# A change to a kernel

A Trainium2 kernel in raw Bass. Each change is traced through the code before it is run; then its result is given, and at the end why.

## The inputs

From the reference program:

~~~python
kernel_name = 'mk_conv_attn_hybrid_d2_conv_nhwc768_r4_42ea50'
~~~

The reference program's inputs, by name, type and shape:

~~~text
x: float32 [8, 16, 16, 192]
L0_conv_n1_w: float32 [192]
L0_conv_n1_b: float32 [192]
L0_conv_qkv_w: float32 [192, 576]
L0_conv_qkv_b: float32 [576]
L0_conv_proj_w: float32 [192, 192]
L0_conv_proj_b: float32 [192]
L0_conv_rel_pos_h: float32 [27, 16]
L0_conv_rel_pos_w: float32 [27, 16]
L0_conv_n2_w: float32 [192]
L0_conv_n2_b: float32 [192]
L0_conv_lin1_w: float32 [192, 768]
L0_conv_lin1_b: float32 [768]
L0_conv_lin2_w: float32 [768, 192]
L0_conv_lin2_b: float32 [192]
L1_attn_W_qkv: float32 [192, 576]
L1_attn_b_qkv: float32 [576]
L1_attn_W_out: float32 [192, 192]
L1_attn_b_out: float32 [192]
L1_ffn_phi: float32 [4, 256, 192]
L1_ffn_w1: float32 [4, 192, 768]
L1_ffn_b1: float32 [4, 768]
L1_ffn_w2: float32 [4, 768, 192]
L1_ffn_b2: float32 [4, 192]
~~~

## The kernel

This version passes the check below. Parts that the changes do not touch are left out, as marked.

~~~python
from contextlib import ExitStack
import concourse.bass as bass
from concourse import mybir
P = 128
F32 = mybir.dt.float32
F32R = mybir.dt.float32r
BF16 = mybir.dt.bfloat16
ALU = mybir.AluOpType
ACT = mybir.ActivationFunctionType
AX = mybir.AxisListType
B, H, W, D = 8, 16, 16, 192
T = H * W
TT = T // P
PAIRS = B // 2
NT = 2 * TT
N = NT * P
R1 = D - P
MLP = 4 * D
MC = MLP // P
WS, NH, HD = 14, 12, 16
G, HG = 3, 4
# ... lines 22 to 34 left out
AH, AD = 3, 64
NE, NS = 4, 256
ST = NE * NS // P
CQ, CK, CV = 0, G * P, 2 * G * P
CL1 = CV + D
CA = CL1 + MLP
CAV = CA + 3 * P
CPHI = CA + 3 * D
# ... lines 43 to 55 left out
def build(nc, x, xe, wall0, wall1, rel, wp, w2a, w2e, bias_cols, bias_rows, b2r, c_ident, c_keys,
          c_border, c_mask, out):
    with ExitStack() as ctx:
        def sb(name, shape, dt=F32):
            return ctx.enter_context(nc.sbuf_tensor(name, shape, dt))
        def sem(name):
            return ctx.enter_context(nc.semaphore(name))
        xres = sb("xres", [P, B * TT, D])
        ws = sb("ws", [P, 4, CW1], F32R)
        with nc.sbuf_tensor("room", [P, 4 * (WALL - CW1)], F32) as room:
            pass
        wx = sb("wx", [P, 4, WALL - CW1], F32R)
        xs = sb("xs", [P, 3, N + P + 4 * QT], F32R)
        ident = sb("ident", [P, P])
        wproj = sb("wproj", [P, 2, 2, D])
        bcol = sb("bcol", [P, 48])
        brow = sb("brow", [P, 2, D])
        stage = sb("stage", [P, 2, CHUNK])
        st6 = sb("st6", [P, NT + 1, 6])
        mv = sb("mv", [P, NT + 1, 2])
        rstd = sb("rstd", [P, NT + 1])
        mhalf = sb("mhalf", [P, NT + 1])
        xn = sb("xn", [P, NT + 1, 256])
        xt = sb("xt", [P, 2, N + P])
        nm = sb("nm", [P, 2, HG])
        rs = sb("rs", [P, 2, HG])
        cnm = nm.rearrange("p a b -> p (a b)").rearrange("p (a b) -> p a b", b=2)
        AREA = 16640
        area = sb("area", [P, AREA])
        ps = ctx.enter_context(nc.psum_tensor("ps", [P, 8, 512], F32))
        def views(spec):
            got, at = [], 0
            for shape in spec:
                size = 1
                for n in shape:
                    size *= n
                v = area[:, at:at + size]
                if len(shape) == 2:
                    v = v.rearrange("p (a b) -> p a b", b=shape[1])
                elif len(shape) == 3:
                    v = v.rearrange("p (a b c) -> p a b c", b=shape[1], c=shape[2])
                elif len(shape) == 4:
                    v = v.rearrange("p (a b c d) -> p a b c d", b=shape[1], c=shape[2], d=shape[3])
                got.append(v)
                at += size
            assert at <= AREA, at
            return got
        (qs, qb, ka, kae, pp, pt, xedge) = views([
            (2 * HP, T), (2 * HP, EREAL), (HP, 2, T), (HP, 2, EKEYS), (2, 2 * UH, EKEYS), (2, 2, 512), (D,)])
        ve = room[:, 0:NT * HP * VB].rearrange("p (t a c) -> p t a c", a=HP, c=VB)
        vee = room[:, NT * HP * VB:(NT + 3) * HP * VB].rearrange("p (t a c) -> p t a c", a=HP, c=VB)
        den = room[:, (NT + 3) * HP * VB:(NT + 3) * HP * VB + 2 * N].rearrange("p (u n) -> p u n", u=2)
        at = (NT + 3) * HP * VB + 2 * N
        relt = room[:, at:at + 2 * W * P].rearrange("p (a b) -> p a b", b=P)
        first = pp.rearrange("p a b c -> p (a b c)")[:, 0:2 * QKV].rearrange("p (k c) -> p k c", k=2)
        kc, kec = pt[:, 0, 1, 0:T], pt[:, 1, 0, 0:EKEYS]
# ... lines 112 to 124 stand in the diff
        ld_x, ld_w, ld_c, ld_l2, ld_w2, ld_p, ld_e, ld_q, ld_r = (
            sem(n) for n in ("ld_x", "ld_w", "ld_c", "ld_l2", "ld_w2", "ld_p", "ld_e", "ld_q", "ld_r"))
        setup_dve, setup_pool, setup_act, dve_own, pool_own = (
            sem(n) for n in ("setup_dve", "setup_pool", "setup_act", "dve_own", "pool_own"))
        w_split, q_hi, q_lo = (
            sem(n) for n in ("w_split", "q_hi", "q_lo"))
        ln_mv, ln_rstd, ln_xn, ln_tr, ln_tr_e, ln_xt, ln_xt_e, ln_hi, ln_split = (
            sem(n) for n in ("ln_mv", "ln_rstd", "ln_xn", "ln_tr", "ln_tr_e", "ln_xt", "ln_xt_e", "ln_hi", "ln_split"))
        a_q, a_k, a_v, a_qraw, a_ka, a_kb, a_ve, a_kae, a_rel, a_qa = (
            sem(n) for n in ("a_q", "a_k", "a_v", "a_qraw", "a_ka", "a_kb", "a_ve", "a_kae", "a_rel", "a_qa"))
        a_qw, a_qb, a_xw = (
            sem(n) for n in ("a_qw", "a_qb", "a_xw"))
        a_s, a_nm, a_p, a_t, a_pta, a_o, a_own, a_on = (
            sem(n) for n in ("a_s", "a_nm", "a_p", "a_t", "a_pta", "a_o", "a_own", "a_on"))
        o_tr, o_td, o_ta, o_proj, o_res = (
            sem(n) for n in ("o_tr", "o_td", "o_ta", "o_proj", "o_res"))
        b_h, b_gelu, b_y, b_res = (
            sem(n) for n in ("b_h", "b_gelu", "b_y", "b_res"))
        c_qk, c_v, c_qt, c_ve, c_s, c_nm, c_p, c_t, c_pt, c_o = (
# ... lines 144 to 153 stand in the diff
        def product(out_, wcols, xcols, weights_moving=False):
            x0, x1, x2 = xcols
            c0, c1 = wcols
            w_ = ws[:, :, c0:c1] if c0 < CW1 else wx[:, :, c0 - CW1:c1 - CW1]
            pairs = [(w_[:, 0], x0), (w_[:, 1], x0), (w_[:, 0], x1), (w_[:, 2], x2), (w_[:, 3], x2)]
            for n, (wp_, xp_) in enumerate(pairs):
                l, r = (xp_, wp_) if weights_moving else (wp_, xp_)
                last = mm(out_, l, r, start=n == 0, stop=n == len(pairs) - 1)
            return last
        def xcols(a, b):
            return [xs[:, k, a:b] for k in range(3)]
        def scols(a, b):
            return [s[:, a:b] for s in slots]
# ... lines 167 to 169 left out
            body(PAIRS - 1, False)
        def unit(u):
            if u < MAIN:
                return QR, 2, 2 * QT, u // HP, u % HP
            return P, 1, EKEYS, None, u - MAIN
# ... lines 175 to 181 stand in the diff
        def slot_cols(t, b, h):
            return t.rearrange("p (e b s) -> p e b s", e=NE, b=2)[:, 2 * h:2 * h + 2, b, :]
        gate = [sem(f"gate_{n}") for n in ("pe", "dve", "pool")]
        def gated(eng, n):
            eng.sem_inc(gate[n], 1)
# ... lines 187 to 196 left out
        def _(sp):
            sp.dma_start(xres[:, 0:NT, :], x[0:N].rearrange("(t p) d -> p t d", p=P)).then_inc(ld_x, 16)
# ... lines 199 to 201 left out
            for dst, src in ((ident[:], c_ident), (bcol[:], bias_cols), (brow[:], bias_rows), (kc, c_keys),
# ... lines 203 to 208 left out
            sp.dma_start(xres[:, NT:, :], x[N:].rearrange("(t p) d -> p t d", p=P)).then_inc(ld_r, 16)
# ... lines 210 to 216 left out
            sp.dma_start(w2x, w2e).then_inc(ld_w2, 16)
            sp.dma_start(b2row, b2r).then_inc(ld_w2, 16)
            for it in range(PAIRS):
                sp.wait_ge(d_res, 1 + NT * (it + 1))
                sp.dma_start(out[it * N:(it + 1) * N].rearrange("(t p) d -> p t d", p=P),
                             xres[:, it * NT:(it + 1) * NT, :]).then_inc(stored, 16)
            sp.wait_ge(stored, 16 * PAIRS)
        @block.gpsimd
        def _(pool):
            nc.gpsimd.memset(mhalf[:], -0.5).then_inc(setup_pool, 1)
            pool.wait_ge(setup_pool, 1)
            nc.gpsimd.memset(ot1[R1:P, :], 1.0).then_inc(setup_pool, 1)
# ... lines 229 to 231 left out
            def norm_scale(f, tiles, k):
# ... lines 233 to 266 left out
            def body(it, nxt, chunks):
# ... lines 268 to 271 left out
                gated(pool, 2)
                for k in range(3):
                    nc.gpsimd.tensor_copy(xs[:, k, N + P:].rearrange("p (i y x) -> p i y x", i=2, x=WS),
                                          xs[:, k, 0:N].bitcast(F32).rearrange("p (i y x) -> p i y x", i=2, x=W)[:, :, 0:WS, 0:WS])\
# ... lines 276 to 279 left out
                gated(pool, 2)
# ... lines 281 to 285 left out
                nc.gpsimd.tensor_copy(kef[:, :, EREAL // 2:EREAL], kf[:, :, WS * W:T]).then_inc(a_kae, 1)
                pool.wait_ge(a_qa, it * 4 + 4)
                pool.wait_ge(a_qw, it * 4 + 4)
                gated(pool, 2)
                nc.gpsimd.tensor_copy(qb[:, :, 0:EREAL // 2].rearrange("p a (y x) -> p a y x", x=EW),
                                      qs.rearrange("p a (y x) -> p a y x", x=W)[:, :, :, WS:W]).then_inc(a_qb, 1)
                nc.gpsimd.tensor_copy(qb[:, :, EREAL // 2:EREAL], qs[:, :, WS * W:T]).then_inc(a_qb, 1)
                if nxt:
                    norm_scale(it + 1, NT + 1, base + 1)
                for c in range(chunks):
                    split_chunk(it * per + QKV_CHUNKS + c, base + nxt + 4 * c)
            with pool.Fori(0, PAIRS - 1) as it:
                body(it, True, per)
# ... lines 299 to 306 stand in the diff
                    if ph == 1 and n == 1:
                        pool.wait_ge(o_res, 1 + 2 * PAIRS)
                    while chunk < upto:
# ... lines 310 to 315 stand in the diff
            start_counts(dve, "dve")
            def tiles_of(n, tiles):
                return [xres[:, n * NT + j, :] for j in range(NT)] + ([xedge] if tiles > NT else [])
            def front_norm(f, n, tiles, used=()):
                front_stats(f, n, tiles)
                front_scale(f, n, tiles, range(tiles), used)
            def front_stats(f, n, tiles):
                xt_ = tiles_of(n, tiles)
                if tiles > NT:
                    dve.wait_ge(ld_e, 16 * n)
                for j in range(tiles):
                    last = V.bn_stats(st6[:, j, :], xt_[j])
                last.then_inc(dve_own, 1)
                dve.wait_ge(dve_own, f + 1)
                gated(dve, 1)
                for j in range(tiles):
                    last = V.bn_aggr(mv[:, j, :], st6[:, j, :])
                last.then_inc(ln_mv, 1)
            def front_scale(f, n, tiles, js, used=()):
                xt_ = tiles_of(n, tiles)
# ... lines 336 to 340 left out
                for j in js:
                    V.tensor_scalar(xn[:, j, 0:D], xt_[j], mv[:, j, 0:1], rstd[:, j:j + 1], ALU.subtract, ALU.mult)
                    last = V.tensor_scalar(xn[:, j, D:256], xt_[j][:, P:D], mv[:, j, 0:1], rstd[:, j:j + 1],
                                           ALU.subtract, ALU.mult)
                if js[-1] == tiles - 1:
                    last.then_inc(ln_xn, 1)
            def front_split(f, tiles, *used, parts=(0, 1, 2)):
                c = tiles * P
                if 0 in parts:
                    dve.wait_ge(ln_xt, 2 * f + 2)
                    if tiles > NT:
                        dve.wait_ge(ln_xt_e, f + 1)
                    for s_, v_ in used:
                        dve.wait_ge(s_, v_)
                    V.tensor_copy(xs[:, 0, 0:c], xt[:, 0, 0:c])
                    V.tensor_copy(xs[:, 2, 0:c], xt[:, 1, 0:c]).then_inc(ln_hi, 1)
                if 1 in parts:
                    dve.wait_ge(ln_hi, f + 1)
                    V.tensor_tensor(xs[:, 1, 0:c], xt[:, 0, 0:c], xs[:, 0, 0:c].bitcast(F32), ALU.subtract)
                if 2 in parts:
                    V.tensor_tensor(xs[R1:P, 2, 0:c], xt[R1:P, 1, 0:c], xs[R1:P, 2, 0:c].bitcast(F32), ALU.subtract)\
                        .then_inc(ln_split, 1)
            def residual(it, banks, ready, n0, done):
                for b in range(2):
                    dve.wait_ge(ready, 2 * n0 + b + 2)
                    rows = xres[:, bass.ds(it * NT + 2 * b, 2), :]
                    V.tensor_tensor(rows, ps[:, banks[b], 0:2 * D].rearrange("p (t d) -> p t d", d=D), rows,
                                    ALU.add).then_inc(done, 1)
# ... lines 369 to 389 left out
            V.tensor_copy(identb[:], ident[:]).then_inc(setup_dve, 1)
            def body_a(it, nxt):
# ... lines 392 to 414 left out
                for u in range(UNITS + 2):
                    if u < UNITS:
# ... lines 417 to 421 left out
                        V.tensor_reduce(nm[0:rows, u % 2, 0:UH * parts],
                                        ps[0:rows, b0:b0 + UH, 0:parts * keys].rearrange("p h (t k) -> p h t k", k=keys),
                                        AX.X, ALU.max, negate=True).then_inc(a_nm, 1)
                    if u >= 2:
# ... lines 426 to 430 left out
                        V.reciprocal(dn, ps[32:64, 6, 0:n]).then_inc(a_own, 1)
# ... lines 432 to 434 left out
                        if parts == 2:
                            V.tensor_tensor(dst[:, i * T:i * T + n], ps[0:32, 6, 0:n], dn, ALU.mult).then_inc(a_on, 1)
                        else:
# ... lines 438 to 442 left out
                            V.tensor_tensor(d3[:, :, WS * W:T], p3[:, :, EREAL // 2:EREAL], n3[:, :, EREAL // 2:EREAL],
                                            ALU.mult).then_inc(a_on, 1)
# ... lines 445 to 453 left out
                    if 13 <= u < 16:
                        front_split(it + 1, front[2], (a_v, 3 * it + 4), parts=(u - 13,))
                residual(it, (6, 7), o_proj, it, o_res)
            loop(dve, body_a)
            def body_b(it, nxt):
                front_norm(it + (PAIRS + 1), it + 1 if nxt else 0, NT)
                front_split(it + (PAIRS + 1), NT, (b_h, MC * it + MC))
# ... lines 461 to 465 left out
            def body_c(it, nxt):
                front = it + (2 * PAIRS + 1), it + 1 if nxt else 0, NT
                front_stats(*front)
                for b in range(2):
                    dve.wait_ge(c_v, it * 2 + b + 1)
                    for t in range(2):
                        last = V.tensor_tensor(cv[:, 2 * b + t, :, 0:AD],
                                               ps[:, 3 + b, t * D:t * D + D].rearrange("p (h c) -> p h c", c=AD),
                                               brow[:, 1, :].rearrange("p (h c) -> p h c", c=AD), ALU.add)
# ... lines 475 to 477 left out
                for u in range(n + 2):
                    if u < n:
# ... lines 480 to 482 left out
                        V.reduce_max(cnm[:, u % 4, 0:1], ps[:, u % 3, 0:P], AX.X, negate=True)
                        V.reduce_max(cnm[:, u % 4, 1:2], ps[:, u % 3, P:3 * P], AX.X, negate=True).then_inc(c_nm, 1)
                    if u >= 2:
# ... lines 486 to 488 left out
                        po = ps[:, 5 + v % 2, 0:2 * (AD + 1)].rearrange("p (t c) -> p t c", c=AD + 1)
                        V.reciprocal(rs[:, v % 2, 0:2], po[:, :, AD]).then_inc(c_own, 1)
                        dve.wait_ge(c_own, base + v + 1)
                        V.tensor_tensor(co[:, 2 * b:2 * b + 2, AD * h:AD * h + AD], po[:, :, 0:AD],
                                        rs[:, v % 2, 0:2].unsqueeze(2).broadcast_to([P, 2, AD]), ALU.mult)\
                                            .then_inc(c_on, 1)
                    if u < 2:
                        front_scale(*front, range(2 * u, 2 * u + 2))
                    if 5 <= u < 8:
                        front_split(it + (2 * PAIRS + 1), NT, (c_v, 2 * it + 2), parts=(u - 5,))
                dve.wait_ge(o_tr, it + 1)
# ... lines 500 to 555 stand in the diff
            A = nc.scalar
            start_counts(act, "act")
            def front_turned(f, tiles, affine):
                for k in range(3 if tiles > NT else 2):
                    front_turned_part(f, affine, k)
            def front_turned_part(f, affine, k):
                def norm(k):
                    if not affine:
                        return {}
                    return dict(scale=bcol[:, affine + k:affine + k + 1], bias=bcol[:, affine + 2 + k:affine + 3 + k])
                if k == 0:
                    act.wait_ge(ln_split, f)
                if k < 2:
                    act.wait_ge(ln_tr, 2 * f + k + 1)
                    A.activation(xt[:, k, 0:N], ps[:, 7, :], ACT.Identity, **norm(k)).then_inc(ln_xt, 1)
                else:
                    act.wait_ge(ln_tr_e, f + 1)
                    for k in range(2):
                        last = A.activation(xt[:, k, N:N + P], ps[:, 7, k * P:k * P + P], ACT.Identity, **norm(k))
                    last.then_inc(ln_xt_e, 1)
            act.wait_ge(ld_q, 32)
            for k in range(2):
                last = A.copy(ws[:, 2 * k, 0:QKV], first[:, k])
            last.then_inc(q_hi, 1)
            act.wait_ge(ld_c, 16 * 6)
            A.copy(ka.rearrange("p a i t -> p (a i) t"), kc.unsqueeze(1).broadcast_to([P, 2 * HP, T]))\
                .then_inc(setup_act, 1)
            front_turned(0, NT + 1, N1)
            A.copy(kae.rearrange("p a i t -> p (a i) t"), kec.unsqueeze(1).broadcast_to([P, 2 * HP, EKEYS]))\
# ... lines 585 to 587 left out
            for a in range(HP):
                for r in (0, 1):
                    src = slice(32 * (2 * (a // G) + r), 32 * (2 * (a // G) + r) + HD)
                    last = A.activation(kae[64 * r:64 * r + HD, a, :, EREAL:EKEYS],
                                        kec[src, EREAL:EKEYS].unsqueeze(1).broadcast_to([HD, 2, EPAD]), ACT.Identity,
                                        bias=bcol[src, G + a % G:G + 1 + a % G])
            last.then_inc(setup_act, 1)
            def body_a(it, nxt):
                for g in range(G):
                    act.wait_ge(a_q, it * G + g + 1)
                    A.activation(qraw[:, g, :], ps[:, g, :], ACT.Identity, bias=bcol[:, g:g + 1]).then_inc(a_qraw, 1)
                for g in (1, 2):
                    act.wait_ge(a_k, it * G + g + 1)
                    for r in range(HG):
                        to = ka[64 * (r % 2):64 * (r % 2) + HD, r // 2 * G + g].rearrange("p i t -> p (i t)")
                        last = A.activation(to, ps[32 * r:32 * r + HD, G + g, :], ACT.Identity, scale=HD ** -0.5,
                                            bias=bcol[32 * r:32 * r + HD, G + g:G + g + 1])
                    last.then_inc(a_kb, 1)
                for q in range(4):
                    act.wait_ge(a_rel, it * 4 + q + 1)
                    position_terms(A.copy, 0, q).then_inc(a_qa, 1)
                base = it * UNITS
                for u in range(UNITS + 1):
                    if u >= 1:
# ... lines 612 to 616 left out
                        A.activation(pt[0:half, (u - 1) % 2, :, 0:wide], ps[0:half, 4:6, 0:wide], ACT.Copy)\
                            .then_inc(a_pta, 1)
                    if u < UNITS:
                        rows, parts, keys, i, h = unit(u)
                        act.wait_ge(a_nm, base + u + 1)
                        for k in range(UH * parts):
                            c0 = k % parts * keys
                            last = A.activation(pp[0:rows, u % 2, k, 0:keys],
                                                ps[0:rows, UH * (u % 2) + k // parts, c0:c0 + keys],
                                                ACT.Exp, bias=nm[0:rows, u % 2, k:k + 1])
# ... lines 627 to 631 left out
            def body_b(it, nxt):
                act.wait_ge(b_y, 1 + it * 2)
                for m in range(MC):
                    act.wait_ge(b_h, it * MC + m + 1)
                    A.activation(hT[:, m, :], ps[:, m % 4, :], ACT.Gelu, bias=bcol[:, L1B + m:L1B + m + 1])\
                        .then_inc(b_gelu, 1)
                front_turned(it + (PAIRS + 1), NT, N2 if nxt else 0)
            loop(act, body_b)
            def body_c(it, nxt):
                act.wait_ge(c_qk, it * 3 + 1)
                A.activation(cqk[:, 0, :], ps[:, 0, :], ACT.Identity, scale=AD ** -0.5, bias=bcol[:, CQB:CQB + 1])
                act.wait_ge(c_qk, it * 3 + 2)
                A.activation(cqk[:, 1, :], ps[:, 1, :], ACT.Identity, bias=bcol[:, CKB:CKB + 1])
                act.wait_ge(c_qk, it * 3 + 3)
                A.activation(cq2[0:AD, 0, :], ps[0:AD, 2, :], ACT.Identity, scale=AD ** -0.5, bias=bcol[0:AD, CQB + 1:CQB + 2])
                A.activation(cq2[0:AD, 1, :], ps[AD:P, 2, :], ACT.Identity, bias=bcol[AD:P, CKB + 1:CKB + 2])\
# ... lines 648 to 650 left out
                for u in range(n + 1):
                    if u < n:
                        act.wait_ge(c_nm, base + u + 1)
                        A.activation(cp[:, u % 2, 0:P], ps[:, u % 3, 0:P], ACT.Exp, bias=cnm[:, u % 4, 0:1])
                        A.activation(cp[:, u % 2, P:3 * P], ps[:, u % 3, P:3 * P], ACT.Exp, bias=cnm[:, u % 4, 1:2])\
                            .then_inc(c_p, 1)
                    if u >= 1:
                        act.wait_ge(c_t, base + u)
                        if u >= 3:
                            act.wait_ge(c_o, base + u - 2)
                        A.activation(cpt[:, (u - 1) % 2, :], ps[:, 3 + (u - 1) % 2, 0:3 * P], ACT.Copy)\
                            .then_inc(c_pt, 1)
                    if u in (2, 3):
                        front_turned_part(it + (2 * PAIRS + 1), 0, u - 2)
# ... lines 665 to 702 stand in the diff
                        front_turned_part(it + (3 * PAIRS + 1), 0, e - 1)
                    act.wait_ge(d_y, 1 + it * 2 * NE + 2 * e)
                    for m in range(MC):
# ... lines 706 to 711 stand in the diff
            tr = nc.tensor.transpose
            start_counts(pe, "pe")
            def front_turn(f, tiles):
                for k in range(3 if tiles > NT else 2):
                    front_turn_part(f, k)
            def front_turn_part(f, k, *free):
# ... lines 718 to 722 left out
                if k < 2:
                    for j in range(NT):
                        last = tr(ps[:, 7, j * P:j * P + P], xn[:, j, k * P:k * P + P], ident[:])
                    last.then_inc(ln_tr, 1)
                else:
                    for k in range(2):
                        last = tr(ps[:, 7, k * P:k * P + P], xn[:, NT, k * P:k * P + P], ident[:])
# ... lines 730 to 735 left out
            def scores_full(u, i, h):
                for t in range(2):
                    for k in range(UH):
                        q = slice(64 * k, 64 * k + 64)
                        keys = ka[q, operands(h), i, :].rearrange("p (y x) -> p y x", x=W)[:, 0:WS, 0:WS]
                        last = mm(ps[0:QR, UH * (u % 2) + k, 2 * QT * t:2 * QT * t + 2 * QT],
                                  qs[q, 2 * operands(h) + i, QR * t:QR * t + QR], keys, start=True, stop=True)
                return last
            def scores_border(u, h):
                for i in range(2):
                    for k in range(UH):
                        q = slice(64 * k, 64 * k + 64)
                        last = mm(ps[64 * i:64 * i + 64, UH * (u % 2) + k, 0:EKEYS],
                                  qb[q, 2 * operands(h) + i, :], kae[q, operands(h), i, :], start=True, stop=True)
                return last
            def queries(g):
                product(ps[:, g, :], (CQ + g * P, CQ + g * P + P), xcols(0, N)).then_inc(a_q, 1)
            def body_a(it, nxt):
                for g in range(G):
                    product(ps[:, 3 + g, :], (CK + g * P, CK + g * P + P), xcols(0, N)).then_inc(a_k, 1)
                pe.wait_ge(o_res, 1 + it * 2)
                pe.wait_ge(a_qraw, it * G + 3)
                gated(pe, 0)
# ... lines 759 to 784 left out
                product(ps[:, V_BANKS[2], 0:D], (CV, CV + D), xcols(N, N + P), True).then_inc(a_v, 1)
                base = it * UNITS
                for u in range(UNITS + 2):
# ... lines 788 to 799 left out
                    if 1 <= u <= UNITS:
# ... lines 801 to 806 left out
                        pe.wait_ge(a_pta, 1 + base + v)
# ... lines 808 to 816 left out
                    if u >= 2:
                        v = u - 2
                        rows, parts, keys, i, h = unit(v)
                        pe.wait_ge(a_pta, 1 + base + v + 1)
# ... lines 821 to 859 left out
            def body_b(it, nxt):
                pe.wait_ge(ln_split, it + (PAIRS + 1))
                for m in range(MC):
                    pe.wait_ge(b_gelu, 1 + it * MC + max(0, m - 3))
                    product(ps[:, m % 4, :], (CL1 + m * P, CL1 + m * P + P), xcols(0, N)).then_inc(b_h, 1)
                front_turn_part(it + (PAIRS + 1), 0)
                pe.wait_ge(ld_l2, 16)
                pe.wait_ge(b_gelu, 1 + it * MC + MC - 1)
                pe.wait_ge(b_res, 1 + it * 2)
                for j in range(NT):
                    dst = ps[:, 4 + j // 2, (j % 2) * D:(j % 2) * D + D]
                    mm(dst, ot1[L2ROW:L2ROW + 1, 0:P], wproj[L2ROW:L2ROW + 1, 0, 1, :], start=True, stop=False)
                    for m in range(MC):
                        if j == 0 and m == MC - 1:
                            pe.wait_ge(b_gelu, 1 + it * MC + MC)
# ... lines 875 to 881 left out
            def queries_keys(split):
                pe.wait_ge(ln_split, split)
                for k in range(3):
                    product(ps[:, k, :], (CA + k * P, CA + k * P + P), xcols(0, N)).then_inc(c_qk, 1)
            queries_keys(2 * PAIRS + 1)
            def body_c(it, nxt):
# ... lines 888 to 891 left out
                for u in range(-2, n + 1):
                    if u < 0:
                        for j in (2 * u + 4, 2 * u + 5):
                            last = product(ps[:, 5 + u, (j % 2) * D:(j % 2) * D + D], (CAV, CAV + D),
                                           xcols(j * P, j * P + P), True)
                        last.then_inc(c_v, 1)
                    if u + 2 < n:
# ... lines 899 to 907 left out
                        t0 = b * T
                        bank = ps[:, v % 3, :]
                        mm(bank[:, 0:P], q[:, t0:t0 + P], k[:, t0:t0 + P], start=True, stop=False)
                        mm(bank[:, 0:P], identb[:], maskb[:], start=False, stop=True)
                        mm(bank[:, P:3 * P], q[:, t0 + P:t0 + T], k[:, t0:t0 + T], start=True, stop=False)
                        mm(bank[:, 2 * P:3 * P], identb[:], maskb[:], start=False, stop=True).then_inc(c_s, 1)
                    if 0 <= u < n:
# ... lines 915 to 919 left out
                        for k in range(3):
                            last = tr(ps[:, 3 + u % 2, k * P:k * P + P], cp[:, u % 2, k * P:k * P + P], ident[:])
                        last.then_inc(c_t, 1)
                    if u >= 1:
# ... lines 924 to 928 left out
                        bank = ps[:, 5 + v % 2, :]
                        mm(bank[:, 0:AD + 1], cpt[:, v % 2, 0:P], cv[:, 2 * b, h, :], start=True, stop=True)
                        mm(bank[:, AD + 1:2 * AD + 2], cpt[:, v % 2, P:2 * P], cv[:, 2 * b, h, :], start=True, stop=False)
                        mm(bank[:, AD + 1:2 * AD + 2], cpt[:, v % 2, 2 * P:3 * P], cv[:, 2 * b + 1, h, :], start=False,
# ... lines 933 to 938 left out
                for j in range(NT):
                    tr(ps[:, 3, j * P:j * P + P], co[:, j, 0:P], ident[:])
                for j in range(NT):
                    last = tr(ps[0:R1, 4, j * P:j * P + P], co[:, j, P:D], ident[:])
                last.then_inc(o_tr, 1)
                pe.wait_ge(o_td, it + 1)
                pe.wait_ge(o_ta, it + 1)
                project(1, (5, 6))
            loop(pe, body_c)
# ... lines 948 to 1002 stand in the diff
                            pe.wait_ge(d_ss, 1 + it * 4 + 4)
                        pe.wait_ge(d_gelu, 1 + it * NE * MC + max(0, e * MC + m - 3))
                        product(ps[:, (e * MC + m) % 4, :], (CW1 + (e * MC + m) * P, CW1 + (e * MC + m) * P + P),
                                scols(512 * e, 512 * e + 512)).then_inc(d_h, 1)
                    pe.wait_ge(d_gelu, 1 + it * NE * MC + e * MC + MC - 1)
                    pe.wait_ge(d_ye, 1 + it * 2 * NE + 2 * e)
                    for b in range(2):
                        for s in range(2):
                            for m in range(MC):
                                if b + s == 0 and m == MC - 1:
                                    pe.wait_ge(d_gelu, 1 + it * NE * MC + e * MC + MC)
                                last = mm(ps[:, 4 + b, s * D:s * D + D], hTd[:, m, b * T + s * P:b * T + s * P + P],
                                          w2x[:, e * MC + m, :], start=m == 0, stop=m == MC - 1)
                        last.then_inc(d_y, 1)
                    if nxt and e < 2:
                        front_turn_part(it + (3 * PAIRS + 1), e)
# ... lines 1019 to 1027 stand in the diff
            loop(pe, body_d)
INPUTS = ("x", "xe", "wall0", "wall1", "rel", "wp", "w2a", "w2e", "bias_cols", "bias_rows", "b2r", "c_ident", "c_keys",
          "c_border", "c_mask")
def lay_out(v):
    import numpy as np
    f = np.float32
# ... lines 1034 to 1042 left out
    wall = np.concatenate([
        spread(qkv[:, 0:D]), spread(qkv[:, D:2 * D]), qkv[:, 2 * D:], v["c_lin1_w"],
        aq[:, 0:P], aq[:, D:D + P], aq[:, P:D], aq[:, D + P:2 * D], aq[:, 2 * D:],
        v["f_phi"].reshape(NE * NS, D).T, v["f_w1"].transpose(1, 0, 2).reshape(D, NE * MLP)], 1)
# ... lines 1047 to 1055 left out
    for n, (w, b) in enumerate(((v["c_proj_w"], v["c_proj_b"]), (v["a_W_out"], v["a_b_out"]))):
        wp[:, n, 0], wp[0:R1, n, 1], wp[R1, n, 1] = w[0:P], w[P:], b
# ... lines 1058 to 1060 left out
    cols[:, 0:G] = spread(cb[None, 0:D]).reshape(G, P).T
    cols[:, 0:G].reshape(HG, 32, G)[:, HD] = 1
    cols[:, G:2 * G] = spread(cb[None, D:2 * D]).reshape(G, P).T
# ... lines 1064 to 1068 left out
    cols[:, L1B:L1B + MC] = v["c_lin1_b"].reshape(MC, P).T
    cols[:, E1B:E1B + NE * MC] = v["f_b1"].reshape(NE * MC, P).T
# ... lines 1071 to 1105 left out
~~~

## The check

Each version is built for the chip and then run in the instruction-level simulator with its race detector on. The run must end, and the outputs must be finite and agree with the reference within bounds. A version can fail by a data race, a semaphore race, a deadlock, NaN or inf, wrong values, a read of memory that it has not written, or a refusal by the build. The simulator fills memory that was never written with NaN and refuses most reads of bytes that still belong to an earlier tile. The race detector takes semaphore waits and drains, with what follows from them, as order. Queue order serves between TensorE's matmuls and transposes, except in the row-tile case below; on another engine it does not order a compute instruction's write after an earlier compute instruction's read, whatever the distance. It also counts as data races, when nothing orders them, two engines on one PSUM bank and 32-partition quadrant, reads included; two matmuls from different row tiles of one tiling mode into one bank and quadrant; and two Pool instructions in which different Q7 cores both read or both write the same 16 partitions, the cores being counted from each operand's start partition. A wait on an engine's compute instruction covers its earlier compute instructions. Most reads of SBUF or PSUM bytes last written under another tensor's name are refused, padding included.

## Change 1, to the kernel above

~~~diff
--- before.py
+++ after.py
@@ -112,13 +112,15 @@
         qraw = pp.rearrange("p a b c -> p (a b c)")[:, 0:G * N].rearrange("p (g n) -> p g n", g=G)
         (hT, w2l) = views([(MC, N), (MC, D)])
         (cqk, cq2, cv, cp, cpt, co) = views([(2, N), (2, N), (NT, AH, AD + 1), (2, 3 * P), (2, 3 * P), (NT, D)])
-        (cc, _, ct, dt_, w2x, b2row) = views([(2, NE * NS), (1024,), (ST, N), (2, ST, T), (NE * MC, D), (NE, D)])
-        dd = cc, dt_[:, 0].rearrange("p s t -> p (s t)").rearrange("p (j c) -> p j c", j=2)
-        yy = area[:, 0:2 * ST * D].rearrange("p (b s d) -> p b s d", b=2, d=D)
-        dstart = 2 * NE * NS + 1024 + ST * N
-        hTd = area[:, dstart:dstart + MC * N].rearrange("p (a b) -> p a b", b=N)
+        (dd, dt_, _, ct, bc, w2x, b2row) = views([
+            (2, 2, NE * NS), (4, 2, T), (ST * 2,), (ST, N), (N,), (NE * MC, D), (NE, D)])
+        yy = area[:, 0:2 * ST * (D + 1)].rearrange("p (b s d) -> p b s d", b=2, d=D + 1)
+        hTd = area[:, 2 * ST * (D + 1):2 * ST * (D + 1) + MC * N].rearrange("p (a b) -> p a b", b=N)
         slots = [ws[:, k, 0:NE * 2 * NS] for k in range(3)]
-        dstat = sb("dstat", [P, 6, 2 * ST])
+        dstat = sb("dstat", [P, 5, 2 * ST])
+        ncm, csum, rcs = (dstat[:, k, :] for k in range(3))
+        pm = dstat[:, 3:5, :].rearrange("p a b -> p (a b)").rearrange("p (n s) -> p n s", s=ST)
+        nrm, rrs = sb("nrm", [P, NT]), sb("rrs", [P, NT])
         identb = sb("identb", [P, P], BF16)
         maskb = sb("maskb", [P, P], BF16)
         ot0, ot1 = area[:, AREA - 2 * N:AREA - N], area[:, AREA - N:AREA]
@@ -144,10 +146,10 @@
             sem(n) for n in ("c_qk", "c_v", "c_qt", "c_ve", "c_s", "c_nm", "c_p", "c_t", "c_pt", "c_o"))
         c_own, c_on = (
             sem(n) for n in ("c_own", "c_on"))
-        d_l, d_nrm, d_c, d_ct, d_cte = (
-            sem(n) for n in ("d_l", "d_nrm", "d_c", "d_ct", "d_cte"))
-        d_lt, d_ncm, d_dt, d_own, d_dn, d_dtr, d_de, d_da = (
-            sem(n) for n in ("d_lt", "d_ncm", "d_dt", "d_own", "d_dn", "d_dtr", "d_de", "d_da"))
+        d_l, d_ra, d_rv, d_rt, d_pm, d_nm, d_bt, d_bc, d_cs, d_ce = (
+            sem(n) for n in ("d_l", "d_ra", "d_rv", "d_rt", "d_pm", "d_nm", "d_bt", "d_bc", "d_cs", "d_ce"))
+        d_ncm, d_dt, d_rc, d_own, d_dn, d_dtr, d_de, d_da = (
+            sem(n) for n in ("d_ncm", "d_dt", "d_rc", "d_own", "d_dn", "d_dtr", "d_de", "d_da"))
         d_st, d_sh, d_ss, d_h, d_gelu, d_y, d_ye, d_o, d_res, stored = (
             sem(n) for n in ("d_st", "d_sh", "d_ss", "d_h", "d_gelu", "d_y", "d_ye", "d_o", "d_res", "stored"))
         mm = nc.tensor.matmul
@@ -175,7 +177,7 @@
         def operands(a):
             return a % 2 * G + a // 2
         from_one = dict(pe=(a_v, a_s, b_y, d_st, d_o, d_y, o_proj), dve=(o_res, b_res, a_on, d_res, d_ye, d_ss),
-                        act=(b_gelu, d_cte, d_gelu, a_pta))
+                        act=(b_gelu, d_gelu, a_pta))
         def start_counts(eng, name):
             for s_ in from_one[name]:
                 eng.sem_inc(s_, 1)
@@ -299,8 +301,19 @@
             body(PAIRS - 1, False, 0)
             k1 = (PAIRS - 1) * (4 * per + 1) + k0
             chunk = A_CHUNKS
+            def dispatch_combine(n):
+                for s in range(ST):
+                    pool.wait_ge(d_rc, n * ST + s + 1)
+                    nc.gpsimd.tensor_tensor(dt_[:, s % 4], dt_[:, s % 4],
+                                            rcs[:, 2 * s:2 * s + 2].unsqueeze(2).broadcast_to([P, 2, T]), ALU.mult)\
+                        .then_inc(d_dn, 1)
+                pool.wait_ge(d_bc, n + 1)
+                for s in range(ST):
+                    nc.gpsimd.tensor_tensor(ct[:, s, :], ct[:, s, :], bc, ALU.add).then_inc(d_cs, 1)
             for ph in range(1, 4):
                 for n in range(PAIRS):
+                    if ph == 3 and n:
+                        dispatch_combine(n - 1)
                     k1 += 1
                     norm_scale(4 * ph + n, NT, k1)
                     upto = min(NCHUNK, A_CHUNKS + max(0, 4 * ph + n - 4) + 2 * max(0, 4 * ph + n - 8))
@@ -310,6 +323,7 @@
                         split_chunk(chunk, k1, experts=chunk >= A_CHUNKS, final=chunk == NCHUNK - 1)
                         k1 += 4
                         chunk += 1
+            dispatch_combine(PAIRS - 1)
         @block.vector
         def _(dve):
             V = nc.vector
@@ -500,56 +514,61 @@
                 V.tensor_copy(ot1[0:R1, :], ps[0:R1, 4, :]).then_inc(o_td, 1)
                 residual(it, (5, 6), o_proj, it + PAIRS, o_res)
             loop(dve, body_c)
-            ncm, csum, rcs, nrm, rsum, rrs = (dstat[:, k, :] for k in range(6))
             def body_d(it, nxt):
-                for n in range(NT + 1):
-                    if n < NT:
-                        dve.wait_ge(d_l, it * NT + n + 1)
-                        V.reduce_max(nrm[:, n:n + 1], ps[:, n % 2 * 2:n % 2 * 2 + 2, :].rearrange("p a c -> p (a c)"),
-                                     AX.X, negate=True).then_inc(d_nrm, 1)
-                        for k in (2 * n, 2 * n + 1):
-                            dve.wait_ge(d_lt, it * ST + k + 1)
-                            V.tensor_reduce(ncm[:, 2 * k:2 * k + 2], ps[:, 6 + k % 2, :].rearrange("p (b t) -> p b t", b=2),
-                                            AX.X, ALU.max, negate=True).then_inc(d_ncm, 1)
-                    if n:
-                        k = 2 * n - 2
-                        dve.wait_ge(d_dt, it * ST + k + 2)
-                        V.reciprocal(rcs[:, 2 * k:2 * k + 4], csum[:, 2 * k:2 * k + 4]).then_inc(d_own, 1)
-                        dve.wait_ge(d_own, it * NT + n)
-                        for st in (k, k + 1):
-                            V.tensor_tensor(dt_[:, :, st, :], dt_[:, :, st, :],
-                                            rcs[:, 2 * st:2 * st + 2].unsqueeze(2).broadcast_to([P, 2, T]),
-                                            ALU.mult).then_inc(d_dn, 1)
-                for b in range(2):
-                    dve.wait_ge(d_dtr, it * NT + 2 * b + 1)
-                    V.tensor_copy(dd[b][:, 0, :], ps[:, 4 * b:4 * b + 2, :].rearrange("p a c -> p (a c)"))\
-                        .then_inc(d_de, 1)
-                for b in range(2):
-                    for h in range(2):
-                        dve.wait_ge(d_sh, it * 4 + 2 * b + h + 1)
-                        bank = 4 * b + h
+                for s in range(ST + 3):
+                    if s < ST:
+                        if s % 2:
+                            dve.wait_ge(d_l, it * ST + s + 1)
+                            V.tensor_copy(ct[:, s, :], ps[:, s % 4, :]).then_inc(d_rv, 1)
+                        dve.wait_ge(d_rv if s % 2 else d_ra, it * 4 + s // 2 + 1)
+                        V.tensor_reduce(ncm[:, 2 * s:2 * s + 2], ct[:, s, :].rearrange("p (b t) -> p b t", b=2),
+                                        AX.X, ALU.max, negate=True).then_inc(d_ncm, 1)
+                    if 1 <= s <= ST:
+                        v = s - 1
+                        dve.wait_ge(d_dt, it * ST + v + 1)
+                        V.reciprocal(rcs[:, 2 * v:2 * v + 2], csum[:, 2 * v:2 * v + 2]).then_inc(d_rc, 1)
+                        dve.wait_ge(d_rt, it * ST + v + 1)
+                        V.tensor_reduce(pm[:, :, v], ps[:, 4 + v % 2, :].rearrange("p (n c) -> p n c", c=P),
+                                        AX.X, ALU.max).then_inc(d_pm, 1)
+                    if s == ST:
+                        dve.wait_ge(d_pm, it * ST + ST)
+                        V.tensor_reduce(nrm[:], pm, AX.X, ALU.max, negate=True).then_inc(d_nm, 1)
+                    if s >= 4 and s % 2 == 0:
+                        dve.wait_ge(d_dtr, it * ST + s - 3)
+                        V.tensor_copy(dd[:, :, :, (s - 4) * P:(s - 3) * P],
+                                      ps[:, 6 + s % 2, :].rearrange("p (b j c) -> p b j c", b=2, c=P)).then_inc(d_de, 1)
+                dve.wait_ge(d_bt, it + 1)
+                V.tensor_copy(bc, ps[:, 4, :]).then_inc(d_bc, 1)
+                for h in range(2):
+                    for b in range(2):
+                        dve.wait_ge(d_sh, it * 4 + 2 * h + b + 1)
+                        bank = 4 * h + 2 * b
                         V.tensor_tensor(slot_cols(slots[1], b, h), ps[:, bank, :].rearrange("p (e s) -> p e s", e=2),
                                         slot_cols(slots[0], b, h).bitcast(F32), ALU.subtract)
                         V.tensor_tensor(slot_cols(slots[2], b, h)[R1:P],
-                                        ps[R1:P, bank + 2, :].rearrange("p (e s) -> p e s", e=2),
+                                        ps[R1:P, bank + 1, :].rearrange("p (e s) -> p e s", e=2),
                                         slot_cols(slots[2], b, h)[R1:P].bitcast(F32), ALU.subtract).then_inc(d_ss, 1)
-                V.reciprocal(rrs[:, 0:NT], rsum[:, 0:NT])
                 if nxt:
                     front_norm(it + (3 * PAIRS + 1), it + 1, NT, [(d_st, 1 + 4 * it + 4)])
                 for e in range(NE):
                     for b in range(2):
                         dve.wait_ge(d_y, 1 + it * 2 * NE + 2 * e + b + 1)
-                        V.tensor_tensor(yy[:, b, 2 * e:2 * e + 2, :],
+                        if e + b == 0:
+                            V.memset(yy[:, :, :, D:D + 1], 1.0)
+                        V.tensor_tensor(yy[:, b, 2 * e:2 * e + 2, 0:D],
                                         ps[:, 4 + b, 0:2 * D].rearrange("p (s d) -> p s d", d=D),
                                         b2row[:, e, :].unsqueeze(1).broadcast_to([P, 2, D]), ALU.add).then_inc(d_ye, 1)
                     if nxt and e == 3:
-                        front_split(it + (3 * PAIRS + 1), NT, (d_l, NT * it + NT), (d_lt, ST * it + ST))
-                for n in range(NT):
-                    if n % 2 == 0:
-                        dve.wait_ge(d_o, 1 + it * 2 + n // 2 + 1)
-                    xt_ = xres[:, it * NT + n, :]
-                    V.scalar_tensor_tensor(xt_, ps[:, 6 + n // 2, (n % 2) * D:(n % 2) * D + D], rrs[:, n:n + 1], xt_,
-                                           ALU.mult, ALU.add).then_inc(d_res, 1)
+                        front_split(it + (3 * PAIRS + 1), NT, (d_l, ST * it + ST))
+                for k in range(2):
+                    dve.wait_ge(d_o, 1 + it * 2 + k + 1)
+                    po = ps[:, 6 + k, 0:2 * (D + 1)].rearrange("p (t c) -> p t c", c=D + 1)
+                    V.reciprocal(rrs[:, 2 * k:2 * k + 2], po[:, :, D]).then_inc(d_own, 1)
+                    dve.wait_ge(d_own, it * 2 + k + 1)
+                    for t in range(2):
+                        xt_ = xres[:, it * NT + 2 * k + t, :]
+                        V.scalar_tensor_tensor(xt_, po[:, t, 0:D], rrs[:, 2 * k + t:2 * k + t + 1], xt_,
+                                               ALU.mult, ALU.add).then_inc(d_res, 1)
             loop(dve, body_d)
         @block.scalar
         def _(act):
@@ -665,38 +684,31 @@
                 act.wait_ge(o_tr, it + 1)
                 A.activation(ot0[:], ps[:, 3, :], ACT.Copy).then_inc(o_ta, 1)
             loop(act, body_c)
-            ncm, csum, rcs, nrm, rsum, rrs = (dstat[:, k, :] for k in range(6))
             def body_d(it, nxt):
-                act.wait_ge(d_o, 1 + it * 2)
-                for n in range(NT + 1):
-                    if n < NT:
-                        act.wait_ge(d_nrm, it * NT + n + 1)
-                        if n >= 2:
-                            act.wait_ge(d_ct, it * NT + n - 1)
-                        A.activation(cc[:, n % 2, :], ps[:, n % 2 * 2:n % 2 * 2 + 2, :].rearrange("p a c -> p (a c)"),
-                                     ACT.Exp, bias=nrm[:, n:n + 1], accum_out=rsum[:, n:n + 1]).then_inc(d_c, 1)
-                    if n:
-                        act.wait_ge(d_ct, it * NT + n)
-                        A.activation(ct[:, :, n * P - P:n * P], ps[:, 4:6, :].rearrange("p a (s c) -> p (a s) c", c=P), ACT.Copy)\
-                            .then_inc(d_cte, 1)
-                    if n < NT:
-                        for k in (2 * n, 2 * n + 1):
-                            act.wait_ge(d_ncm, it * ST + k + 1)
-                            for b in range(2):
-                                last = A.activation(dt_[:, b, k, :], ps[:, 6 + k % 2, b * T:b * T + T], ACT.Exp,
-                                                    bias=ncm[:, 2 * k + b:2 * k + b + 1],
-                                                    accum_out=csum[:, 2 * k + b:2 * k + b + 1])
-                            last.then_inc(d_dt, 1)
-                for b in range(2):
-                    act.wait_ge(d_dtr, it * NT + 2 * b + 2)
-                    A.activation(dd[b][:, 1, :], ps[:, 4 * b + 2:4 * b + 4, :].rearrange("p a c -> p (a c)"), ACT.Copy)\
-                        .then_inc(d_da, 1)
-                for b in range(2):
-                    for h in range(2):
-                        act.wait_ge(d_st, 1 + it * 4 + 2 * b + h + 1)
-                        bank = 4 * b + h
+                for s in range(ST + 4):
+                    if s < ST:
+                        if s % 2 == 0:
+                            act.wait_ge(d_l, it * ST + s + 1)
+                            A.activation(ct[:, s, :], ps[:, s % 4, :], ACT.Copy).then_inc(d_ra, 1)
+                        act.wait_ge(d_ncm, it * ST + s + 1)
+                        if s >= 4:
+                            act.wait_ge(d_dtr, it * ST + s - 3)
+                        for b in range(2):
+                            last = A.activation(dt_[:, s % 4, b, :], ct[:, s, b * T:b * T + T], ACT.Exp,
+                                                bias=ncm[:, 2 * s + b:2 * s + b + 1],
+                                                accum_out=csum[:, 2 * s + b:2 * s + b + 1])
+                        last.then_inc(d_dt, 1)
+                    if s >= 4 and s % 2:
+                        act.wait_ge(d_dtr, it * ST + s - 3)
+                        A.activation(dd[:, :, :, (s - 4) * P:(s - 3) * P],
+                                     ps[:, 6 + s % 2, :].rearrange("p (b j c) -> p b j c", b=2, c=P), ACT.Copy)\
+                            .then_inc(d_da, 1)
+                for h in range(2):
+                    for b in range(2):
+                        act.wait_ge(d_st, 1 + it * 4 + 2 * h + b + 1)
+                        bank = 4 * h + 2 * b
                         A.activation(slot_cols(slots[0], b, h), ps[:, bank, :].rearrange("p (e s) -> p e s", e=2), ACT.Copy)
-                        A.activation(slot_cols(slots[2], b, h), ps[:, bank + 2, :].rearrange("p (e s) -> p e s", e=2),
+                        A.activation(slot_cols(slots[2], b, h), ps[:, bank + 1, :].rearrange("p (e s) -> p e s", e=2),
                                      ACT.Copy).then_inc(d_sh, 1)
                 for e in range(NE):
                     if nxt and e in (1, 2):
@@ -706,6 +718,9 @@
                         act.wait_ge(d_h, it * NE * MC + e * MC + m + 1)
                         A.activation(hTd[:, m, :], ps[:, (e * MC + m) % 4, :], ACT.Gelu_apprx_tanh,
                                      bias=bcol[:, E1B + e * MC + m:E1B + e * MC + m + 1]).then_inc(d_gelu, 1)
+                for s in range(ST):
+                    act.wait_ge(d_cs, it * ST + s + 1)
+                    A.activation(ct[:, s, :], ct[:, s, :], ACT.Exp).then_inc(d_ce, 1)
             loop(act, body_d)
         @block.tensor
         def _(pe):
@@ -948,55 +963,55 @@
             pe.wait_ge(o_res, 1 + 4 * PAIRS)
             def body_d(it, nxt):
                 pe.wait_ge(ln_split, it + (3 * PAIRS + 1))
-                for n in range(NT + 1):
-                    if n < NT:
-                        if n >= 2:
-                            pe.wait_ge(d_c, it * NT + n - 1)
-                        for c in range(2):
-                            last = product(ps[:, n % 2 * 2 + c, :], (CPHI + 512 * c, CPHI + 512 * c + 512),
-                                           xcols(n * P, n * P + P), True)
-                        last.then_inc(d_l, 1)
-                    if n:
-                        pe.wait_ge(d_c, it * NT + n)
-                        if n > 1:
-                            pe.wait_ge(d_cte, 1 + it * NT + n - 1)
-                        for s in range(ST):
-                            last = tr(ps[:, 4 + s // 4, (s % 4) * P:(s % 4) * P + P], cc[:, (n - 1) % 2, s * P:s * P + P], ident[:])
-                        last.then_inc(d_ct, 1)
-                    if n < NT:
-                        for k in (2 * n, 2 * n + 1):
-                            if k < 2:
-                                pe.wait_ge(d_res, 1 + it * NT)
-                            else:
-                                pe.wait_ge(d_dt, it * ST + k - 1)
-                            product(ps[:, 6 + k % 2, :], (CPHI + k * P, CPHI + k * P + P), xcols(0, N))\
-                                .then_inc(d_lt, 1)
-                def turn_dispatch(n, tiles):
-                    for s in tiles:
-                        last = tr(ps[:, 2 * n + s // 4, (s % 4) * P:(s % 4) * P + P],
-                                  dt_[:, n // 2, s, n % 2 * P:n % 2 * P + P], ident[:])
-                    return last
-                pe.wait_ge(d_dn, it * ST + ST - 2)
-                for n in range(2):
-                    turn_dispatch(n, range(ST - 2))
-                pe.wait_ge(d_dn, it * ST + ST)
-                pe.wait_ge(d_cte, 1 + it * NT + NT)
+                def to_slots(b, h):
+                    for part in range(2):
+                        for j in range(2):
+                            last = mm(ps[:, 4 * h + 2 * b + part, :], xn[:, 2 * b + j, part * P:part * P + P],
+                                      dd[:, b, j, 512 * h:512 * h + 512], start=j == 0, stop=j == 1)
+                    last.then_inc(d_st, 1)
+                for s in range(ST + 3):
+                    if s < ST:
+                        if s >= 4:
+                            pe.wait_ge(d_rv if s % 2 else d_ra, it * 4 + s // 2 - 1)
+                        product(ps[:, s % 4, :], (CPHI + s * P, CPHI + s * P + P), xcols(0, N)).then_inc(d_l, 1)
+                    if 1 <= s <= ST:
+                        v = s - 1
+                        pe.wait_ge(d_rv if v % 2 else d_ra, it * 4 + v // 2 + 1)
+                        if v >= 2:
+                            pe.wait_ge(d_pm, it * ST + v - 1)
+                        for n in range(NT):
+                            last = tr(ps[:, 4 + v % 2, n * P:n * P + P], ct[:, v, n * P:n * P + P], ident[:])
+                        last.then_inc(d_rt, 1)
+                    if s >= 3:
+                        v = s - 3
+                        if v == 0:
+                            pe.wait_ge(d_res, 1 + it * NT)
+                        pe.wait_ge(d_dn, it * ST + v + 1)
+                        if v >= 2:
+                            pe.wait_ge(d_da if v % 2 else d_de, it * 4 + v // 2)
+                        for n in range(NT):
+                            last = tr(ps[:, 6 + v % 2, n * P:n * P + P],
+                                      dt_[:, v % 4, n // 2, n % 2 * P:n % 2 * P + P], ident[:])
+                        last.then_inc(d_dtr, 1)
+                    if s == ST + 1:
+                        pe.wait_ge(d_de, it * 4 + 2)
+                        pe.wait_ge(d_da, it * 4 + 2)
+                        gated(pe, 0)
+                        to_slots(0, 0)
+                pe.wait_ge(d_nm, it + 1)
                 for n in range(NT):
-                    turn_dispatch(n, range(ST - 2, ST) if n < 2 else range(ST)).then_inc(d_dtr, 1)
+                    last = tr(ps[:, 4, n * P:n * P + P], nrm[:, n:n + 1].broadcast_to([P, P]), ident[:])
+                last.then_inc(d_bt, 1)
+                to_slots(1, 0)
+                pe.wait_ge(d_bc, it + 1)
+                pe.wait_ge(d_de, it * 4 + 4)
+                pe.wait_ge(d_da, it * 4 + 4)
+                gated(pe, 0)
                 for b in range(2):
-                    pe.wait_ge(d_de, it * 2 + b + 1)
-                    pe.wait_ge(d_da, it * 2 + b + 1)
-                    if b:
-                        gated(pe, 0)
-                    for h in range(2):
-                        for part in range(2):
-                            for j in range(2):
-                                last = mm(ps[:, 4 * b + 2 * part + h, :], xn[:, 2 * b + j, part * P:part * P + P],
-                                          dd[b][:, j, 512 * h:512 * h + 512], start=j == 0, stop=j == 1)
-                        last.then_inc(d_st, 1)
+                    to_slots(b, 1)
                 pe.wait_ge(ld_w2, 32)
                 pe.wait_ge(w_split, NCHUNK - QKV_CHUNKS)
-                pe.wait_ge(d_ss, 1 + it * 4 + 3)
+                pe.wait_ge(d_ss, 1 + it * 4 + 2)
                 for e in range(NE):
                     for m in range(MC):
                         if e == 0 and m == 2:
@@ -1019,9 +1034,11 @@
                 pe.wait_ge(d_ye, 1 + it * 2 * NE + 2 * NE - 2)
                 for n in range(NT):
                     for s in range(ST):
+                        if n == 0:
+                            pe.wait_ge(d_ce, it * ST + s + 1)
                         if n == 0 and s == ST - 2:
                             pe.wait_ge(d_ye, 1 + it * 2 * NE + 2 * NE)
-                        last = mm(ps[:, 6 + n // 2, (n % 2) * D:(n % 2) * D + D], ct[:, s, n * P:n * P + P],
+                        last = mm(ps[:, 6 + n // 2, (n % 2) * (D + 1):(n % 2 + 1) * (D + 1)], ct[:, s, n * P:n * P + P],
                                   yy[:, n // 2, s, :], start=s == 0, stop=s == ST - 1)
                     if n % 2:
                         last.then_inc(d_o, 1)
~~~

### Trace

1. The diff, hunk by hunk.
- Views: `dd` (2,2,1024), `dt_` (4,2,256), a gap of 16, `ct`, new `bc`, `w2x`, `b2row`. `yy` rows become D+1 wide, `hTd` moves behind `yy`, `dstat` has 5 rows (`ncm`, `csum`, `rcs`, `pm`), `nrm` and `rrs` are new tensors.
- Semaphores renamed and added; `d_cte` leaves the ACT `from_one` list.
- Pool: new `dispatch_combine` scales `dt_` and adds `bc` to `ct`.
- DVE `body_d`: odd-s evacuation of banks s%4, `ncm`, `rcs`, `pm` from banks 4/5, `dd` from bank 6, `bc`, new slot banks, ones column, final division.
- ACT `body_d`: even-s evacuation, Exp into `dt_[:, s%4]`, `dd` from bank 7, late Exp on `ct`.
- PE `body_d`: logits, two transpose streams, `to_slots`, `nrm` transpose, 193-wide combine.

2. Layout in floats (ST=8, N=512). `dd` 0:4096, `dt_` 4096:6144, gap to 6160, `ct` 6160:10256, `bc` 10256:10768, `w2x` 4608 to 15376, `b2row` to 16144, under AREA 16640. `yy` is 2·8·193 = 3088 wide, at 0:3088. `hTd` is 3088:6160 and ends exactly where `ct` starts. The old `w2x` began at 2048+1024+4096+4096 = 11264, so it now starts 496 lower. The waits before its DMA are left out (lines 210 to 216). The phase C views total 1024+1024+780+768+768+768 = 5132, well below 10768.

3. Banks 0–3 and `ct`. Does logit product s overwrite bank s%4 before it is copied? For s=4 PE waits `d_ra` ≥ 4it+1 (copy of s=0), for s=5 `d_rv` ≥ 4it+1 (s=1), for s=7 `d_rv` ≥ 4it+2 (s=3). All match. At s=0 of the next trip the banks were last read by the Gelu ops, covered by PE's earlier wait for the last `d_gelu`. New writes of `ct` follow `d_l`, a PE instruction queued after the previous combine matmuls that read `ct`. DVE waits on its own `d_rv` before the reduce.

4. Banks 4/5 and `pm`. For v=2 PE waits `d_pm` ≥ 8it+1, the reduce of v=0 on bank 4; v=7 waits 8it+6, v=5 on bank 5. `pm` is 16·2 = 32 floats viewed (4,8), fully written before `dve.wait_ge(d_pm, it * ST + ST)`. The `nrm` transpose into bank 4 waits `d_nm`, which covers every `pm` read. `nrm` of the next trip is written after DVE passed `d_bt`. This stream is ordered.

5. `dt_` ring and banks 6/7. ACT at s=4 waits `d_dtr` ≥ 8it+1, the transposes of slot 0, before refilling. Pool waits `d_rc`, which follows DVE's wait on `d_dt`. PE v=2 waits `d_de` ≥ 4it+1 (DVE s=4 copied bank 6), v=3 `d_da` ≥ 4it+1 (ACT s=5, bank 7), v=7 `d_da` ≥ 4it+3. DVE increments at s=4,6,8,10 and ACT at s=5,7,9,11: four each. First use of bank 6 waits `d_res` ≥ 1+4it, which also covers bank 7.

6. A cycle? DVE s=4 needs `d_dtr` 1 (PE s=3, after `d_dn` 1, from DVE s=1) and `d_dt` 4 and `d_rt` 4 (PE s=4, needing `d_rv` 2 and `d_pm` 2, both earlier). PE s=5 needs `d_de` 1, given at the end of DVE s=4, whose needs stop at PE s=4. At s=9 PE waits `d_de`, `d_da` ≥ 2, given at s=6 and s=7. ACT s=11 needs `d_dtr` 8 from PE s=10. Pool then waits `d_bc`, which needs only `d_bt`. In Pool, `dispatch_combine(n - 1)` precedes `norm_scale(12 + n)`, whose statistics DVE issues late in trip n−1, matching the order. No cycle from the printed lines.

7. Gate counts. Old `body_d` called `gated(pe, 0)` once per trip; the new one calls it twice. `gated` is only `eng.sem_inc(gate[n], 1)`, and no printed line waits on `gate`, so no count conflict can be shown.

8. `to_slots`. (0,0) writes banks 0,1 at s=9: banks 0,1 last read at s=4 (`d_ra` 3, waited at v=4) and s=5 (`d_rv` 3, at v=5). It reads `dd[:,0,j,0:512]`, tiles 0–3, covered by `d_de`,`d_da` ≥ 2. (1,0) writes banks 2,3, covered by waits at v=6,7. (0,1) writes banks 4,5 after `d_bc`; (1,1) banks 6,7 after `d_de`,`d_da` ≥ 4. `d_st` order is 2h+b, as ACT waits. ACT overwrites `ws` slots after `d_st` 1, later than all eight logit products. DVE reads bank and bank+1 after `d_sh`.

9. Expert phase. `d_ss` ≥ 1+4it+2 means both h=0 blocks: experts 0,1 slots complete, banks 0–3 free. m=2 waits all four. `hTd` 3088:4096 overlaps `dd`, and 4096:6160 overlaps `dt_`: Gelu follows `d_h`, which covers `to_slots` and the transposes, and through `d_dn` Pool's scaling. The memset into `yy` follows `d_y`, after all `dd` reads; `d_ye` covers it for the combine. Next trip, `dd` writes over `yy` follow `d_dtr`, and `dt_` Exp writes over `hTd` follow `d_ncm` ← `d_l`. Ordered through PE.

10. Pool's add on `ct`. Earlier readers: DVE reduces (before `d_bc`), PE transposes (`d_rt` via DVE `d_pm`), ACT Exp s (`d_dt` 8 via DVE's wait). All precede `d_bc`. Next `bc` write: DVE passed `d_o` ← `d_ce` ← `d_cs`. All Pool operands of `dispatch_combine` start at partition 0, so cores agree. `rcs` rewritten next trip: `d_dn` → PE → `d_o` → DVE. `ncm` rewritten next trip after DVE's `d_dt` waits; `csum` rewritten after `d_ncm`, which covers the reciprocals.

11. `rrs` and `xn`. The reciprocal for k writes `rrs[2k:2k+2]`, last read by the previous trip's `scalar_tensor_tensor` on DVE. Chain: `d_res` ≥ 1+4it waited by PE at v=0, then `d_o`. Closed. `front_split` drops the `d_lt` wait; all `xs` readers are now the eight `d_l` products.

12. Values. Dispatch: softmax over tokens per batch, `ct[:, s]` viewed (b t); transposes give (b j c) matching `dd`. Transposing `nrm[:, n]` broadcast gives out[i, p] = nrm[p, n] on every partition, the negated token max. The ones column yields the denominator. The combine writes columns 0:193 and 193:386 of a bank, groups sequential. The second starts at byte 772, 4-byte aligned; the C phase group at column 65 is likewise odd, and the element-alignment rule permits it.

13. Legality. The transpose input with free step 0: dim 0 steps one row, as the Trainium skill page "SBUF — State Buffer" requires; on a zero later step for TensorE the Trainium skill does not say. Pool touches only SBUF. The 4-D `dd` destination has three free dims.

14. Weighing. No certain fault appears in the printed lines. Residual risks are the zero-step transpose operand and the unseen `w2x` load wait. The riskiest new access is Pool's in-place add on `ct`, closed by `pool.wait_ge(d_bc, n + 1)`. The version is expected to pass.

Verdict before the run: it passes the check (chance of passing: 66 in 100).

### Result

The version passed the check. It also gave the right result on a Trainium2 chip.

## Why change 1 passed

A near version failed with a data race:

~~~text
PsumBankConflict: PSUM bank conflict (core 0): Activation READ(ps) and the earlier DVE READ(ps) both use PSUM bank 0, partitions 0-31, and nothing orders them: the earlier instruction is DVE instruction #774 and engine Activation is only synchronized with DVE instructions through #773.
Prior Instruction I-1671 : DVE TensorReduce wait:S[d_l]>=R[DVE_tmp_1668] out=[dt.float32@dstat_set:[[80, 128], [1, 2]]] in=[dt.float32@ps_set:[[4096, 128], [256, 2], [1, 256]]] op=AluOpType.max axis=AxisListType.X negate=True  update:S[d_ncm]++1
[cut]
~~~

From that version to this one (the hunks that bear on the fault; 3 others are left out):

~~~diff
--- before.py
+++ after.py
@@ -518,9 +518,10 @@
                 for s in range(ST + 3):
                     if s < ST:
-                        dve.wait_ge(d_l, it * ST + s + 1)
-                        V.tensor_reduce(ncm[:, 2 * s:2 * s + 2], ps[:, s % 4, :].rearrange("p (b t) -> p b t", b=2),
+                        if s % 2:
+                            dve.wait_ge(d_l, it * ST + s + 1)
+                            V.tensor_copy(ct[:, s, :], ps[:, s % 4, :]).then_inc(d_rv, 1)
+                        dve.wait_ge(d_rv if s % 2 else d_ra, it * 4 + s // 2 + 1)
+                        V.tensor_reduce(ncm[:, 2 * s:2 * s + 2], ct[:, s, :].rearrange("p (b t) -> p b t", b=2),
                                         AX.X, ALU.max, negate=True).then_inc(d_ncm, 1)
-                        if s % 2:
-                            V.tensor_copy(ct[:, s, :], ps[:, s % 4, :]).then_inc(d_rv, 1)
                     if 1 <= s <= ST:
                         v = s - 1
@@ -694,5 +695,5 @@
                             act.wait_ge(d_dtr, it * ST + s - 3)
                         for b in range(2):
-                            last = A.activation(dt_[:, s % 4, b, :], ps[:, s % 4, b * T:b * T + T], ACT.Exp,
+                            last = A.activation(dt_[:, s % 4, b, :], ct[:, s, b * T:b * T + T], ACT.Exp,
                                                 bias=ncm[:, 2 * s + b:2 * s + b + 1],
                                                 accum_out=csum[:, 2 * s + b:2 * s + b + 1])
~~~

The weak spot was the logit banks `ps[:, s % 4, :]`. The deciding rule is in the message and in the Trainium skill page "PSUM — Partial Sum Buffer", which agree: two engines on one bank and quadrant collide, reads against reads included.

In the near version, DVE's `tensor_reduce` into `ncm` read the bank after `dve.wait_ge(d_l, it * ST + s + 1)`. That is I-1671: it waits `d_l`, updates `d_ncm` and reads bank 0. The ScalarE side is cut from the message. It is likely `A.activation(ct[:, s, :], ps[:, s % 4, :], ACT.Copy)` for even `s`, which waits only on that same `d_l` count. The Exp waits `d_ncm` and so follows the reduce.

That copy stands unchanged in the passing version. It is safe because each bank now has one reader per product: ScalarE for even `s`, DVE for odd `s`. The reduce reads `ct[:, s, :]` in SBUF, after `dve.wait_ge(d_rv if s % 2 else d_ra, it * 4 + s // 2 + 1)`.

The Exp also reads `ct`. In the near version, for odd `s`, it read the bank while DVE's `tensor_copy`, issued after the `d_ncm` increment, was unordered with it. That would be a second conflict (not run).

The trace in hindsight. The forecast was right. Step 3 came closest to the cause: it matched each bank to one copier (`d_ra` 4it+1 for s=4, `d_rv` 4it+2 for s=7). For the banks it tested only overwrites by TensorE, never two engines reading one bank, and it omitted DVE's `d_ra` wait for even `s`. Step 14 ranked Pool's add on `ct` riskiest; the near version broke on bank 0 instead. Step 2 rested on left-out lines (the `w2x` load waits); the check found no race or deadlock there. The zero-step transpose operand of step 13 was accepted by the build and gave the right result in the chip run.

To carry over. When a change splits PSUM evacuation between ScalarE and VectorE, list every reader of each bank and quadrant and check that any two on different engines are ordered, for example by a semaphore between them. Both waiting on the same TensorE count does not order them.
